# A change to a kernel

A Trainium2 kernel in raw Bass. Each change is traced through the code before it is run; then its result is given, and at the end why.

## The inputs

From the reference program:

~~~python
kernel_name = 'mk_decoder_preln_d1_seqx_r4_23ee3c'
~~~

The reference program's inputs, by name, type and shape:

~~~text
x: float32 [4, 512, 512]
ctx_512: float32 [4, 512, 128]
L0_attn_weight_qkv: float32 [3072, 512]
L0_attn_weight_proj: float32 [512, 2048]
L0_ffn_gate_w: float32 [8, 512]
L0_ffn_w1: float32 [8, 352, 512]
L0_ffn_w2: float32 [8, 352, 512]
L0_ffn_w3: float32 [8, 512, 352]
L0_ffn_sw1: float32 [704, 512]
L0_ffn_sw2: float32 [704, 512]
L0_ffn_sw3: float32 [512, 704]
~~~

## The kernel

This version passes the check below. Parts that the changes do not touch are left out, as marked.

~~~python
from collections import namedtuple
from contextlib import ExitStack
import concourse.bass as bass
from concourse import mybir
P = 128
ALU = mybir.AluOpType
ACT = mybir.ActivationFunctionType
AX_X = mybir.AxisListType.X
F32 = mybir.dt.float32
F32R = mybir.dt.float32r
BF16 = mybir.dt.bfloat16
BATCH, SEQ, HID = 4, 512, 512
TOK_TILES = SEQ // P
TILES = BATCH * TOK_TILES
KC = HID // P
GROUPS, QPG, D = 4, 4, 128
NPROJ = QPG + 2
EPS = 1e-5
MASKED = -3.0e38
LARGEST = 3.4028234e38
ATT_SCALE = float(D) ** -0.5
PROJ_ORDER = [QPG, QPG + 1, 0, 1, 2, 3]
UNITS = QPG * TOK_TILES
N_HEAD = BATCH * QPG
SPLIT_OUT = [9, 11, 13, 15]
EARLY_TILES = 2 * TOK_TILES
LATE_TILES = {}
for batch, steps in ((2, [(0, s) for s in (0, 2, 4, 6, 8, 10, 11, 12, 13, 14, 15)]),
                     (3, [(1, s) for s in (0, 1, 6, 8, 9, 10, 11, 12, 13, 14)] + [(2, 1)])):
    tiles = [batch * TOK_TILES + t for t in range(TOK_TILES)]
    for at, ops in zip(steps, [[("stats", tiles[0])], [("stats", tiles[1])], [("stats", tiles[2])],
                               [("stats", tiles[3]), ("gather", batch)], [("norm", batch)],
                               [("stage", tiles[0])], [("stage", tiles[1])], [("xt", tiles[0]), ("stage", tiles[2])],
                               [("xt", tiles[1]), ("stage", tiles[3])], [("xt", tiles[2])], [("xt", tiles[3])]]):
        LATE_TILES[at] = ops
class Count:
    def __init__(self, sem, start=0):
        self.sem, self.start, self.n = sem, start, 0
    def mark(self, ins):
        ins.then_inc(self.sem, 1)
        self.n += 1
        return self.start + self.n
    def seal(self, eng, ins):
        eng.wait_ge(self.sem, self.mark(ins))
def side_work(b, first, last):
    plan = {1: ["q3"], 7: ["k"], 9: ["v"], 11: ["q0"], 13: ["q1"], 15: ["vt", "q2"]}
    if b == BATCH - 2 and last:
        plan[14], plan[15] = ["q2"], ["vt", "q3"]
    if b == BATCH - 1 and last:
        plan = {18: ["y0"]}
    if b > 0 or not first:
        plan[3], plan[4], plan[5] = ["y0"], ["y1", "y2"], ["y3"]
    return plan
FIRST_TURNS = [("k", 0), ("q", 0), ("q", 1), ("m", 0)]
S_FIRST = 30
START_CHAINS = {(2, 6): [("moments",)], (2, 8): [("roots",)], (3, 1): [("queries",)]}
START_END = {(3, 1): [("first_t", "k", 0)], (3, 2): [("first_t", "q", 0)], (3, 4): [("first_t", "q", 1)],
             (3, 14): [("first_t", "m", 0)]}
for at, us in ((6, (0, 1)), (7, (2, 3)), (8, (4, 5)), (10, (10, 11)), (11, (12, 13)), (12, (14, 15)), (17, (28, 29))):
    START_END[3, at] = [("first_s", u) for u in us]
for at, us in ((9, (6, 7)), (13, (16, 17)), (17, (20, 21))):
# ... lines 62 to 68 stand in the diff
        plan = side_work(b, first, last)
        for s in range(UNITS + (3 if b == BATCH - 1 and last else 0)):
            score, done = b * UNITS + s + 1, b * UNITS + s - 1
            if s < UNITS and score < BATCH * UNITS + (not last):
                ops.append(("score", score))
            if b == 0 and s in SPLIT_OUT:
                ops.append(("split_out", SPLIT_OUT.index(s)))
            if b == BATCH - 1 and 2 <= s < 2 + NPROJ and not last:
                ops.append(("split_in", s - 2))
            ops += [("chain", c, b if (c, s) == ("q3", 1) else (b + 1) % BATCH) for c in plan.get(s, []) if c[0] != "y"]
            ops += [("out", int(c[1]), b if s > UNITS else b - 1) for c in plan.get(s, []) if c[0] == "y"]
            ops += LATE_TILES.get((b, s), []) if first else []
            ops += START_CHAINS.get((b, s), []) if last else []
            if s <= UNITS + 1 and done % TOK_TILES == 0 and (done >= TOK_TILES or not first):
                ops.append(("pv", done // TOK_TILES - 1))
            if s <= UNITS and (done >= 0 or not first):
                ops.append(("turn", done))
            ops += START_END.get((b, s), []) if last else []
    return ops
PROLOGUE = [(0, ()), (1, ()), (2, ()), (3, range(4, EARLY_TILES)), (4, ())]
N_PRE = len(PROLOGUE)
def is_chain(op):
    return op[0] in ("out", "xt") or (op[0] == "chain" and op[1] != "vt")
def is_turn(op):
    return op[0] == "turn" or (op[0] == "chain" and op[1] == "vt")
FIRST, MIDDLE, LAST = (True, False), (False, False), (False, True)
STEPS = {place: attention_steps(*place) for place in (FIRST, MIDDLE, LAST)}
N_CHAIN = sum(map(is_chain, STEPS[MIDDLE]))
N_TURN = sum(map(is_turn, STEPS[MIDDLE]))
LAST_CHAINS = sum(map(is_chain, STEPS[LAST]))
N_UNIT, N_QKV, N_SPLIT = BATCH * UNITS, BATCH * NPROJ, NPROJ + QPG
assert N_CHAIN % 2 == 0 and N_TURN % 2 == 0 and N_HEAD % 2 == 0
N_LATE = TILES - EARLY_TILES
def walk(place):
    c, t, k = (TOK_TILES - N_LATE, 1, 0) if place == FIRST else (0, 0, 0)
    for op in STEPS[place]:
        yield op, c, t, k
        c += is_chain(op)
        t += is_turn(op)
        k += is_chain(op) and op[0] == "chain"
def chains_done(g, c):
    return N_PRE - TOK_TILES + N_LATE + N_CHAIN * g + c + 1
# ... lines 111 to 139 left out
    tiles = slice(first, first + n)
    eng.wait_ge(count.sem, count.start + count.n)
    count.mark(eng.memset(st["nt"][:, tiles], 0.0))
    for t in range(first, first + n):
        ready = count.mark(eng.bn_aggr(st["mv"][:, t, :], st["stats"][:, t, :]))
    eng.wait_ge(count.sem, ready)
    eng.tensor_scalar(st["ve"][:, tiles], st["mv"][:, tiles, 1], EPS, None, ALU.add).then_inc(s_var, 1)
def roots(eng, count, st, first, n, s_pow, pow_value):
    tiles = slice(first, first + n)
    ve, rstd, nt = st["ve"][:, tiles], st["rstd"][:, tiles], st["nt"][:, tiles]
    eng.wait_ge(s_pow, pow_value)
    count.seal(eng, eng.tensor_tensor(nt, rstd, rstd, ALU.mult))
    count.seal(eng, eng.tensor_tensor(nt, nt, ve, ALU.mult))
    count.seal(eng, eng.tensor_scalar(nt, nt, -0.5, 1.5, ALU.mult, ALU.add))
    count.seal(eng, eng.tensor_tensor(rstd, rstd, nt, ALU.mult))
KV, XG, XD = 8, 4, 16
X_SCALE = XD ** -0.5
SLOT = 64
QUERY_AT = [(2, 6), (3, 1), (3, 4), (4, 0)]
X_PART, X_ROWS = 3 * XD, 3 * XD + 2
ITEMS = BATCH * KV
S_UNITS = XG * TOK_TILES
VW = 32
def turns_in(m, k):
    if k == 2 and m + 1 < ITEMS:
        return [("m", m + 1)]
    if k == 4 and m % 2 == 0 and m + 4 < ITEMS:
        return [("q", m // 2 + 2)]
    if k == 4 and m % KV == 1 and m + KV < ITEMS:
        return [("k", m // KV + 1)]
    if k == 6 and m >= 2:
        return [("o", m - 2)]
    return []
END = ITEMS - 1
EARLY_FFN = {(END - 1, 3): [("both", 0)], (END - 1, 5): [("both", 1)], (END, 1): [("both", 2)],
             (END, 3): [("row", t) for t in range(TOK_TILES)],
             (END + 1, 1): [("x", 0)], (END + 1, 3): [("x_low", 0), ("g", 0)]}
def cross_steps(m):
    ops = []
    for k in range(8):
        at = S_FIRST + S_UNITS * m + 2 * k
        units = [("s", n) for n in (at, at + 1) if n < S_UNITS * ITEMS]
        ops += units[0:1]
# ... lines 183 to 190 stand in the diff
        ops += [("f",) + op for op in EARLY_FFN.get((m, k), [])]
        ops.append(("end", k))
    return ops
X_TURNS = FIRST_TURNS + [op[1:] for item in range(ITEMS + 2) for op in cross_steps(item) if op[0] == "t"]
def taken(kind, n):
    return sum(what != "o" for what, _ in X_TURNS[:X_TURNS.index((kind, n)) + 1])
def score_of(u):
    return u // 8 * 2 + u % 2, u % 8 // 2
def block_of(n):
    return n // 8 * 2 + n % 2, n // 2 % TOK_TILES, n ^ 1
def half_of(h, rows):
    return slice(h % 2 * SLOT, h % 2 * SLOT + rows)
EXPERTS, WIDE, SHARED = 8, 352, 704
ROWS = EXPERTS * WIDE + SHARED
PAIR = 2 * P
N_PAIR = 2 * (-(-ROWS // (2 * PAIR)))
ROWS_PAD = N_PAIR * PAIR
KINDS = EXPERTS + 1
PARTS = 3 * KINDS
TOP = 2
N_ROUTED = (TOP * BATCH * SEQ - EXPERTS) // P + EXPERTS
N_SMALL = EXPERTS + 1
N_BIG = (N_ROUTED - N_SMALL) // 2
assert 2 * N_BIG + N_SMALL == N_ROUTED
N_SLOT = N_BIG + N_SMALL
BIG = 2 * P
SORTED = N_ROUTED * P
THRESHOLDS = BATCH * SEQ // BIG
WC = 3
ROWS_LAST = WIDE - 2 * P
TAIL_TILES = 5
HEAD_TILES = TILES - TAIL_TILES
N_Y = HEAD_TILES + N_ROUTED + TAIL_TILES
RING = 3
Y_RING = 4
SMALL_AT = [(2 * i + 1) * N_SLOT // (2 * N_SMALL) for i in range(N_SMALL)]
BIG_AT = [s for s in range(N_SLOT) if s not in SMALL_AT]
COLUMN = {s: n for n, s in enumerate(BIG_AT + SMALL_AT)}
Step = namedtuple("Step", "x load y opens closes")
def ffn_steps():
    steps = [Step(t, n, t, n == 0, n == 1) for n in range(2) for t in range(2)]
    for t in range(2, HEAD_TILES):
        steps += [Step(t, n, t, n == 0, n == 1) for n in range(2)]
    x = HEAD_TILES
    for s in range(N_SLOT):
        for _ in range(2 if COLUMN[s] < N_BIG else 1):
            steps.append(Step(x, 2 + s, x, True, True))
# ... lines 238 to 273 left out
def build(nc, x, ctx_in, w_qkv_t, w_proj_t, gate_t, w1_t, w2_t, w3_t, kinds, out):
# ... lines 275 to 280 left out
    w_v = w_qkv_t.rearrange("(c p) (g n) -> g p c n", p=P, g=GROUPS)
    wo_v = w_proj_t.rearrange("(g h p) n -> g p h n", p=P, g=GROUPS)
    with ExitStack() as whole:
# ... lines 284 to 287 left out
        ps = whole.enter_context(nc.psum_tensor("ps", [P, 8, 512], F32))
# ... lines 289 to 322 left out
        s_res = sem("s_res")
# ... lines 324 to 333 left out
        s_ta = sem("s_ta")
# ... lines 335 to 351 left out
        s_st = sem("s_st")
        s_xe = sem("s_xe")
# ... lines 354 to 391 left out
        XST, XS, XO, XT = 0, 3, 6, 7
# ... lines 393 to 399 left out
        xh = sba("xh", [P, KC, BATCH * SEQ], F32R)
        with ExitStack() as come:
            staged = come.enter_context(nc.sbuf_tensor("staged", [P, KC, BATCH * SEQ], F32))
        xl = sba("xl", [P, KC, BATCH * SEQ], F32R)
        wh = sba("wh", [P, KC, NPROJ * P], F32R)
        woh = sba("woh", [P, QPG, HID], F32R)
        with ExitStack() as come:
            w_raw = come.enter_context(nc.sbuf_tensor("w_raw", [P, KC, NPROJ * P], F32))
            wo_raw = come.enter_context(nc.sbuf_tensor("wo_raw", [P, QPG, HID], F32))
        wl = sba("wl", [P, KC, NPROJ * P], F32R)
        wol = sba("wol", [P, QPG, HID], F32R)
        qh = sba("qh", [P, QPG, SEQ], F32R)
        ql = sba("ql", [P, QPG, SEQ], F32R)
        kh = sba("kh", [P, 2, SEQ], F32R)
        kl = sba("kl", [P, 2, SEQ], F32R)
        v_t = sba("v_t", [P, SEQ])
        vh = sba("vh", [P, 2, TOK_TILES, D], F32R)
        vl = sba("vl", [P, 2, TOK_TILES, D], F32R)
        pth = sba("pth", [P, 4 * TOK_TILES - 3, P], F32R)
        ptl = sba("ptl", [P, 4 * TOK_TILES - 3, P], F32R)
        probs_all = sba("probs", [P, TOK_TILES * (TOK_TILES + 1) // 2 * P])
        probs = [probs_all[:, i * (i + 1) // 2 * P:(i + 1) * (i + 2) // 2 * P] for i in range(TOK_TILES)]
        ah = sba("ah", [P, QPG, SEQ], F32R)
        al = sba("al", [P, QPG, SEQ], F32R)
        mask = sba("mask", [P, SEQ])
        nmax = sba("nmax", [P, 4])
        rsum = sba("rsum", [P, 4])
        rinv = sba("rinv", [P, 4])
        pa.close()
        pb = ExitStack()
        def sbb(name, shape, dt=F32):
            return pb.enter_context(nc.sbuf_tensor(name, shape, dt))
        xn = sbb("xn", [P, TOK_TILES, HID])
        ctx_s = sbb("ctx_s", [P, TOK_TILES, KV * XD])
        ctx_p = sbb("ctx_p", [P, TOK_TILES, KV * XD])
        vx = sbb("vx", [P, 2, KV, TOK_TILES, VW])
        k_raw = sbb("k_raw", [P, SEQ])
        k_hi = sbb("k_hi", [P, SEQ])
        k_lo = sbb("k_lo", [P, SEQ])
        q_raw = sbb("q_raw", [P, SEQ])
        q_hi = sbb("q_hi", [P, SEQ])
        q_lo = sbb("q_lo", [P, SEQ])
        xmax = sbb("xmax", [P, 2, 2, 2, TOK_TILES])
        xm = sbb("xm", [P, 2, 2, 2, 2 * TOK_TILES])
# ... lines 444 to 456 stand in the diff
            return pc.enter_context(nc.sbuf_tensor(name, shape, dt))
        def block_of_weights(n):
            w12h, w3h = sbc(f"w12h{n}", [P, KC, 2, WIDE], F32R), sbc(f"w3h{n}", [P, WC, HID], F32R)
            with ExitStack() as come:
                w12_raw = come.enter_context(nc.sbuf_tensor(f"w12_raw{n}", [P, KC, 2, WIDE], F32))
                w3_raw = come.enter_context(nc.sbuf_tensor(f"w3_raw{n}", [P, WC, HID], F32))
            w12l, w3l = sbc(f"w12l{n}", [P, KC, 2, WIDE], F32R), sbc(f"w3l{n}", [P, WC, HID], F32R)
            return w12_raw, w3_raw, w12h, w12l, w3h, w3l
        pd = ExitStack()
        fn_all = pd.enter_context(nc.sbuf_tensor("fn_all", [P, TILES, HID], F32))
        pd.close()
        weights_2 = block_of_weights(2)
        x_h = sbc("x_h", [P, 2, KC, P], F32R)
        x_l = sbc("x_l", [P, 2, KC, P], F32R)
        xg = sbc("xg", [P, 2, KC, P])
        y_s = sbc("y_s", [P, Y_RING, HID])
        fn = sbc("fn", [P, TAIL_TILES, HID])
        mixed = sbc("mixed", [P, 8, HID])
        hid = sbc("hid", [P, 2, WIDE])
        hh = sbc("hh", [P, 2, WC, P], F32R)
        hl = sbc("hl", [P, 2, WC, P], F32R)
        logit = sbc("logit", [P, TILES, EXPERTS])
        gprob = sbc("gprob", [P, TILES, EXPERTS])
        ghit = sbc("ghit", [P, TILES, EXPERTS])
        gpos = sbc("gpos", [P, TILES, EXPERTS])
        gmax = sbc("gmax", [P, TILES])
        gkey = sbc("gkey", [P, TILES])
        share = sbc("share", [P, TOP, TILES])
        pick = sbc("pick", [P, TOP, TILES, EXPERTS])
        chosen = sbc("chosen", [P, TILES, EXPERTS], BF16)
        place_f = sbc("place_f", [P, TOP, TILES])
        place = sbc("place", [P, TOP, TILES], mybir.dt.int32)
        total = sbc("total", [P, EXPERTS])
        counts_e = sbc("counts_e", [P, 2, EXPERTS])
        ends = sbc("ends", [P, 2, EXPERTS])
        begins = sbc("begins", [P, 2, EXPERTS])
        limit = sbc("limit", [P, EXPERTS])
        shift = sbc("shift", [P, EXPERTS])
        grid = sbc("grid", [P, 2, EXPERTS, EXPERTS])
        grid_s = sbc("grid_s", [P, N_SLOT, EXPERTS])
        grid_b = sbc("grid_b", [P, N_SMALL, EXPERTS])
        slot_f = sbc("slot_f", [P, N_SLOT])
# ... lines 499 to 510 left out
        sbc("behind", [P, 3 * SEQ + 160])
# ... lines 512 to 519 left out
        k_way = nc.dram_tensor("k_way", (2, X_PART, KV, SEQ), F32).ap()
        q_way = nc.dram_tensor("q_way", (2, X_PART, 2 * XG, SEQ), F32).ap()
        m_way = nc.dram_tensor("m_way", (2, 2, 2, 2, SEQ), F32).ap()
        block = whole.enter_context(nc.Block())
        @block.sync
        def _(sp):
# ... lines 526 to 531 left out
            for g in range(GROUPS - 1):
                for n in range(NPROJ):
                    sp.wait_ge(s_g, chains_done(g, last_use(n)))
                    sp.dma_start(w_raw[:, :, columns(n)], w_v[g + 1][:, :, columns(n)]).then_inc(s_wp[n], 16)
                sp.wait_ge(s_g, chains_done(g + 1, TOK_TILES))
                sp.dma_start(wo_raw[:, :, :], wo_v[g + 1]).then_inc(s_wo, 16)
            sp.wait_ge(s_q, N_QKV * GROUPS)
# ... lines 539 to 569 left out
            def take_queries(m):
# ... lines 571 to 573 left out
                for side in range(2):
                    at = m % 2 * XG + side
                    sp.dma_start(q3[side * SLOT:side * SLOT + X_PART, m % 4, :, :],
                                 q_way[m // 2 % 2, :, at:at + 3:2, :]).then_inc(s_xq3[m % 4], 16)
            def move_maxima(m):
                sp.wait_ge(s_ta, taken("m", m))
# ... lines 580 to 589 left out
            for side in range(2):
                sp.dma_start(k3[side * SLOT + X_PART:side * SLOT + X_ROWS, :, :],
                             q3[0:2, 0, 0:1, :].to_broadcast([2, KV, SEQ])).then_inc(s_one, 16)
# ... lines 593 to 637 left out
            for m in range(ITEMS):
# ... lines 639 to 646 left out
                for kind, n in turns_in(m, 4):
                    if kind == "q":
# ... lines 649 to 698 left out
        def _(pool):
# ... lines 700 to 706 left out
            pool.affine_select(out=mask[:, SEQ - P:], in_=mask[:, SEQ - P:], compare_op=ALU.is_ge, fill=MASKED, base=0,
# ... lines 708 to 715 left out
            pool.wait_ge(s_q, N_QKV * GROUPS)
            one = ones[:, :]
            pool.tensor_tensor(q3[0:2, 0, 0, :].bitcast(F32R), one[0:2].to_broadcast([2, SEQ]), one[0:2].to_broadcast([2, SEQ]), ALU.mult)\
                .then_inc(s_pc, 1)
            def both_parts(raw, hi, lo, s_hi, s_lo, n):
                pool.tensor_tensor(hi[:, :].bitcast(F32R), raw[:, :], one.to_broadcast([P, SEQ]), ALU.mult).then_inc(s_hi, 1)
                pool.wait_ge(s_hi, n + 1)
                pool.tensor_tensor(lo[:, :].bitcast(F32R), raw[:, :], hi[:, :], ALU.subtract).then_inc(s_lo, 1)
            def split_keys(b):
                pool.wait_ge(s_ta, taken("k", b))
# ... lines 726 to 728 left out
            def split_queries(a):
                pool.wait_ge(s_ta, taken("q", a))
# ... lines 731 to 766 left out
            def add_result(n):
                pool.wait_ge(s_od, n + 1)
                at = n % KV * XG * XD
                dst = res[:, :, :].rearrange("p (b t) c -> p b t c", b=BATCH)[:, n // KV, :, at:at + XG * XD]
# ... lines 771 to 779 left out
            def cross(m):
                b, kv = m // KV, m % KV
                if m == KV:
                    pool.wait_ge(s_res, GROUPS * TILES + 1)
# ... lines 784 to 794 left out
                for kind, n in turns_in(m, 4):
                    if kind == "q":
# ... lines 797 to 847 left out
        def _(pe):
# ... lines 849 to 859 left out
            def project(piece, b, bank, low_of=None):
                toks = slice(b * SEQ, (b + 1) * SEQ)
# ... lines 862 to 894 left out
            def chain_taken(g, place, c):
# ... lines 896 to 898 left out
                elif before[0][0][0] == "out":
                    i, b = before[0][0][1:]
                    pe.wait_ge(s_res, TILES * g + b * TOK_TILES + i + 2)
# ... lines 902 to 907 left out
            def turn_up(kind, n):
                if kind == "k":
                    pe.wait_ge(s_cp, n + 1)
                    for i in range(TOK_TILES):
                        ins = turned(pe, ps[:, XT, i * P:(i + 1) * P],
                                     ctx_p[:, i, :], ident[:, :])
                elif kind == "q":
                    pe.wait_ge(s_xn2, TOK_TILES * (n // (KV // 2) + 1))
                    at = n % (KV // 2) * P
                    for i in range(TOK_TILES):
                        ins = turned(pe, ps[:, XT, i * P:(i + 1) * P],
                                     xn[:, i, at:at + P], ident[:, :])
                else:
                    pe.wait_ge(s_ml, n + 1)
                    ins = turned(pe, ps[0:32, XT, 0:P], xm[:, n % 2].rearrange("p s l h -> p (s l h)"), ident[:, :])
                ins.then_inc({"k": s_kt, "q": s_qt, "m": s_mt}[kind], 1)
# ... lines 924 to 932 left out
            def first_score(u, g, place, c):
# ... lines 934 to 939 left out
                if u == 1:
                    pe.wait_ge(s_ta, taken("q", 1))
                if u == 21:
                    pe.wait_ge(s_ta, taken("m", 0))
                score(u, first_bank(u))
            def output(i, bank):
                toks = slice(i * P, (i + 1) * P)
                products(pe, ps[:, bank, :],
                         [(a[:, h, toks], w[:, h, :])
                          for a, w in ((ah, woh), (ah, wol), (al, woh)) for h in range(QPG)]).then_inc(s_g, 1)
            def group(g, place):
                for op, c, t, k in walk(place):
                    if op[0] == "first_t":
# ... lines 953 to 956 left out
                        if op != ("first_t",) + FIRST_TURNS[0]:
                            pe.wait_ge(s_ta, taken(*op[1:]) - 1)
# ... lines 959 to 981 left out
                                                p[:, 4 * j:3 * j + TOK_TILES, :].rearrange("p i n -> p (i n)"),
                                                start=(j == TOK_TILES - 1 and (v, p) == (vh, pth)), stop=True,
                                                skip_group_check=True)
                            if j == TOK_TILES // 2 and place == LAST:
                                for u in START_MID.get(op[1], ()):
                                    first_score(u, g, place, c)
                        pv.then_inc(s_pv, 1)
                    elif op[0] == "out":
                        i, b = op[1:]
                        if i == 0:
                            pe.wait_ge(s_al, N_HEAD * g + QPG * (b + 1))
                            pe.wait_ge(s_wl, N_SPLIT * g + (N_SPLIT if b >= 0 else 0))
                            if place == LAST and b == BATCH - 1:
                                pe.wait_ge(s_xmax, LATE_FIRST)
                        chain_taken(g, place, c)
                        if place == LAST and b == BATCH - 2 and c % 2:
                            pe.wait_ge(s_ta, taken("q", int(i == TOK_TILES - 1)))
                        output(i, XO if place == LAST and b == BATCH - 1 else G_BANK + c % 2)
                    elif op[0] == "xt":
                        pe.wait_ge(s_xn, op[1] + 1)
                        chain_taken(g, place, c)
                        for j in range(KC):
                            ins = turned(pe, ps[:, G_BANK + c % 2, j * P:(j + 1) * P],
                                         staged[:, j, op[1] * P:(op[1] + 1) * P], ident[:, :])
                        ins.then_inc(s_g, 1)
                    elif is_chain(op):
                        n = piece_of(op[1])
                        if place == FIRST and op[1] == "k" and op[2] >= EARLY_TILES // TOK_TILES:
                            pe.wait_ge(s_xl, TOK_TILES * (op[2] + 1))
                        if op[2] == 0:
                            pe.wait_ge(s_wl, N_SPLIT * g + (NPROJ if op[1] == "q3" else N_SPLIT + n + 1))
                        chain_taken(g, place, c)
                        project(n, op[2], c % 2)
                    elif op[0] == "chain":
                        pe.wait_ge(s_q, N_PRE + N_QKV * g + k - 1)
                        pe.wait_ge(s_tl, turns_done(g, t) - 1)
                        turn_v((1 + t) % 2)
            group(0, FIRST)
            for g in range(1, GROUPS - 1):
                group(g, MIDDLE)
            group(GROUPS - 1, LAST)
            def cross(m):
                for op in cross_steps(m):
# ... lines 1025 to 1030 stand in the diff
                            pe.wait_ge(s_ta, taken(*X_TURNS[at - 1]))
                        if kind != "o":
                            turn_up(kind, n)
                        else:
                            pe.wait_ge(s_oe, n + 1)
                            for i in range(TOK_TILES):
                                ins = turned(pe, ps[:, XT, i * P:(i + 1) * P], o_t[:, n % 2, i * P:(i + 1) * P],
                                             ident[:, :])
# ... lines 1039 to 1045 stand in the diff
                        score(u, XS + u % 3)
                    elif op[0] == "st":
                        h, t, n = block_of(op[1])
                        if n == 0:
                            pe.wait_ge(s_m3[m % 2], 32 * (m // 2 + 1))
                        n += S_UNITS * m
                        if n >= 3:
                            pe.wait_ge(s_xe, n - 2)
                        rows = half_of(h, X_ROWS)
                        pe.matmul(ps[:, XST + n % 3, :], k3[rows, m % KV, t * P:(t + 1) * P].bitcast(F32R),
                                  q3[rows, m % 4, h // 2, :].bitcast(F32R), start=True, stop=True).then_inc(s_st, 1)
                    elif op[:2] == ("f", "g"):
                        turn_for_logits(op[2])
                    elif op[:2] == ("f", "x"):
                        turn_x(op[2])
                    elif op[0] == "pv":
                        j, n = op[1], m - 1
# ... lines 1063 to 1075 stand in the diff
            def bank_of_turn(kind, n):
                at = TURNS.index((kind, n))
                if at == 0:
                    pe.wait_ge(s_xmax, S_UNITS * ITEMS)
                if at >= 2:
                    before, m = TURNS[at - 2]
                    pe.wait_ge(s_gh if before == "g" else s_fl, m + 1)
                return TURN + at % 2
            def turn_row(bank, src):
                for c in range(KC):
                    ins = turned(pe, ps[:, bank, c * P:(c + 1) * P], src[:, c * P:(c + 1) * P], ident[:, :])
                return ins
            def turn_for_logits(t):
                pe.wait_ge(s_fn, t + 1)
                turn_row(bank_of_turn("g", t), fn_all[:, t, :]).then_inc(s_gt, 1)
            def turn_x(n):
                bank = bank_of_turn("x", n)
                if routed(n) is not None:
                    q = routed(n)
                    pe.wait_ge(s_xr[q % 4], 16 * (q // 4) + 16)
                    src = mixed[:, q % 4, :]
                elif n < HEAD_TILES:
                    pe.wait_ge(s_fn, n + 1)
                    src = fn_all[:, n, :]
                else:
                    pe.wait_ge(s_fn, TILES + TAIL_TILES)
                    src = fn[:, tile_of(n) - HEAD_TILES, :]
                turn_row(bank, src).then_inc(s_ft, 1)
            def logits(t):
                pe.wait_ge(s_gh, t + 1)
                if t == 0:
                    pe.wait_ge(s_gw, 16)
                for c in range(KC):
                    ins = pe.matmul(gate_ps[:, t, :], xg[:, t % 2, c, :], gate_s[:, c, :], start=(c == 0), stop=True,
                                    skip_group_check=True)
                ins.then_inc(s_lg, 1)
            def ranks():
                pe.wait_ge(s_pick, 1)
                every = chosen[:, :, :].rearrange("p t e -> p (t e)")
                pe.matmul(rank_ps[:, 0:EXPERTS * TILES], before_t[:, :], every, start=True, stop=True)
                for n in range(1, TILES + 1):
                    ins = pe.matmul(rank_ps[:, EXPERTS * n:], ones_b[:, :], every[:, 0:EXPERTS * (TILES + 1 - n)],
                                    start=False, stop=True, skip_group_check=True)
# ... lines 1119 to 1145 left out
            def results(i):
# ... lines 1147 to 1155 left out
                for a, w in ((hh, w3h), (hh, w3l), (hl, w3h)):
                    for k in range(WC):
                        rows = P if k + 1 < WC else ROWS_LAST
                        pairs.append((a[0:rows, i % 2, k, :], w[buf][0:rows, k, :]))
# ... lines 1160 to 1188 left out
        def _(act):
# ... lines 1190 to 1210 left out
            def exponentials(g, u):
                w = (u % TOK_TILES + 1) * P
                act.wait_ge(s_max, N_UNIT * g + u + 1)
                act.activation(probs[u % 4][:, 0:w], probs[u % 4][:, 0:w], ACT.Exp, scale=-1.0,
# ... lines 1215 to 1230 left out
            def take_turned(kind, n):
                act.wait_ge({"k": s_kt, "q": s_qt, "m": s_mt}[kind], n + 1)
                if kind == "m":
                    if n >= 2:
                        act.wait_ge(s_ms, 16 * (n - 1))
                    act.copy(m_t[0:32, n % 2, :], ps[0:32, XT, 0:P]).then_inc(s_ta, 1)
                else:
                    if n:
                        act.wait_ge({"k": s_xkl, "q": s_xql}[kind], n)
                    act.copy({"k": k_raw, "q": q_raw}[kind][:, :], ps[:, XT, :]).then_inc(s_ta, 1)
            def group(g, place):
                for op, c, t, k in walk(place):
                    if op[0] == "first_t":
                        take_turned(op[1], op[2])
                    elif op[0] == "score":
                        exponentials(g, op[1])
                    elif op[0] == "split_out":
                        if op[1] == 0:
                            act.wait_ge(s_wo, 16 * g + 16)
                        act.copy(woh[:, op[1], :], wo_raw[:, op[1], :]).then_inc(s_wh, 1)
                    elif op[0] == "split_in":
                        split_in(op[1], 16 * g + 32)
                    elif op[0] == "turn":
                        i = op[1] % TOK_TILES
                        act.wait_ge(s_t, turns_done(g, t))
                        act.copy(pth[:, i:4 * i + 1:3, :],
                                 ps[:, T_BANK + (1 + t) % 2, 0:(i + 1) * P].rearrange("p (j n) -> p j n", n=P))\
                           .then_inc(s_te, 1)
                    elif op[0] == "pv":
                        act.wait_ge(s_pv, N_HEAD * g + op[1] + 1)
                        act.copy(ah[:, op[1] % QPG, :], ps[:, O_BANK + op[1] % 2, :]).then_inc(s_ah, 1)
                    elif op[0] == "xt":
                        act.wait_ge(s_g, chains_done(g, c))
                        high(op[1], G_BANK + c % 2)
                    elif op[0] == "chain" and is_chain(op):
                        act.wait_ge(s_g, chains_done(g, c))
                        take(piece_of(op[1]), op[2], c % 2).then_inc(s_q, 1)
                    elif op[0] == "chain":
                        act.wait_ge(s_t, turns_done(g, t))
                        act.copy(vh[:, op[2] % 2, :, :],
                                 ps[:, T_BANK + (1 + t) % 2, :].rearrange("p (j d) -> p j d", j=TOK_TILES))\
                           .then_inc(s_te, 1)
            group(0, FIRST)
            for g in range(1, GROUPS - 1):
                group(g, MIDDLE)
            group(GROUPS - 1, LAST)
            def cross(m):
                for op in cross_steps(m):
                    if op[0] == "st":
# ... lines 1280 to 1286 stand in the diff
                    elif op[:2] == ("f", "g"):
                        take_for_logits(op[2])
                    elif op[:2] == ("f", "x"):
                        high_x(op[2])
                    elif op == ("pv", TOK_TILES - 1):
                        act.wait_ge(s_xpv, m)
                        act.copy(o_t[:, (m - 1) % 2, :], ps[:, XO, :]).then_inc(s_oe, 1)
            def take_for_logits(t):
                act.wait_ge(s_gt, t + 1)
                if t >= 2:
                    act.wait_ge(s_lg, t - 1)
                act.copy(xg[:, t % 2], ps[:, TURN + TURNS.index(("g", t)) % 2, :].rearrange("p (c n) -> p c n", c=KC))\
                    .then_inc(s_gh, 1)
            def high_x(n):
                act.wait_ge(s_ft, n + 1)
                if n >= 2:
                    act.wait_ge(s_h2, X_LAST[n - 2] + 1)
                act.copy(x_h[:, n % 2], ps[:, TURN + TURNS.index(("x", n)) % 2, :].rearrange("p (c n) -> p c n", c=KC))\
                    .then_inc(s_fh, 1)
            def high_w(which, load):
                buf = load % RING
                act.wait_ge(s_wd[which][buf], 16 * (load // RING) + 16)
                if which < 2:
                    act.copy(w12h[buf][:, :, which, :], w12_raw[buf][:, :, which, :])\
                        .then_inc((s_a1, s_a2)[which], 1)
                else:
                    act.copy(w3h[buf][:, :, :], w3_raw[buf][:, :, :]).then_inc(s_a3, 1)
            def silu(i):
                act.wait_ge(s_h1, i + 1)
                if i >= 2:
                    act.wait_ge(s_ht, i - 1)
                act.activation(hid[:, i % 2, :], ps[:, H1, 0:WIDE], ACT.Silu).then_inc(s_si, 1)
            def high_hidden(i):
                act.wait_ge(s_ht, i + 1)
                if i >= 2:
                    act.wait_ge(s_y, i - 1)
                act.copy(hh[:, i % 2].rearrange("p k n -> p (k n)"), ps[:, HT, 0:WC * P]).then_inc(s_hh, 1)
            def take_result(n):
                q = routed(n)
                act.wait_ge(s_y, X_LAST[n] + 1)
                if q >= Y_RING:
                    act.wait_ge(s_ys[q % Y_RING], 16 * (q // Y_RING))
# ... lines 1329 to 1331 left out
            for i in range(N_FFN):
# ... lines 1333 to 1350 left out
                if i == PICK_STEP:
                    act.wait_ge(s_lb, 1)
                    act.activation(gprob[:, :, :], logit[:, :, :], ACT.Exp).then_inc(s_la, 1)
            high_hidden(N_FFN - 1)
        @block.vector
        def _(dve):
            dve.nop().then_inc(s_res, 1)
# ... lines 1358 to 1399 left out
            def maxima(g, u):
                w = (u % TOK_TILES + 1) * P
                dve.wait_ge(s_s, N_UNIT * g + u + 1)
                dve.tensor_tensor_reduce(probs[u % 4][:, 0:w], ps[:, S_BANK + u % 2, 0:w], mask[:, SEQ - w:],
# ... lines 1404 to 1431 left out
            def query(b, t):
                at = "p (a d j) -> p a j d"
                dve.tensor_scalar(xn[:, t, :].rearrange(at, d=XD, j=2 * XG),
                                  res_b[:, b, t, :].rearrange("p (a j d) -> p a j d", d=XD, j=2 * XG), mv[:, t, 0:1],
# ... lines 1436 to 1457 left out
            def last_turns(place):
                turns = []
                for op, c, t, k in walk(place):
                    if op[0] == "score":
                        turns = []
                    if op[0] == "turn":
                        turns.append((op, t))
                return turns
            def output(tile, bank, ready):
                dve.wait_ge(s_g, ready)
                dve.tensor_tensor(res[:, tile, :], ps[:, bank, :], res[:, tile, :], ALU.add).then_inc(s_res, 1)
            def group(g, place, base):
# ... lines 1470 to 1473 left out
                for op, c, t, k in walk(place):
                    if op[0] == "moments":
                        dve.wait_ge(s_res, TILES * g + TOK_TILES + 1)
# ... lines 1477 to 1479 left out
                    elif op[0] == "queries":
                        dve.wait_ge(s_q, N_QKV * GROUPS)
# ... lines 1482 to 1513 left out
                    if op[0] == "turn":
                        lag.append((op, t))
# ... lines 1516 to 1532 left out
                    elif op[0] == "out":
                        late_out = place == LAST and op[2] == BATCH - 1
                        output(op[2] % BATCH * TOK_TILES + op[1], XO if late_out else G_BANK + c % 2, chains_done(g, c))
                if place == LAST:
                    for turn in lag:
                        low_turned(g, *turn)
                return count.n
            base = count.n
            used = group(0, FIRST, base)
            base += used - N_UNIT
            for g in range(1, GROUPS - 1):
                used = group(g, MIDDLE, N_UNIT * g + base)
            assert used == N_UNIT
            used = group(GROUPS - 1, LAST, N_UNIT * (GROUPS - 1) + base)
            count = Count(s_dve, N_UNIT * (GROUPS - 1) + base + used)
            def norm_piece(b, kv, k):
                if b == BATCH - 1:
                    if 2 <= kv < 5 and k % 2:
                        if k == 1:
                            dve.wait_ge(s_to, KV * (kv - 1))
                        tile_moments(dve, count, res_b[:, kv - 2], norm, (kv - 2) * TOK_TILES, k // 2)
                    if 3 <= kv < 6 and k == 0:
                        gather_moments(dve, count, norm, (kv - 3) * TOK_TILES, TOK_TILES, s_var)
                    if 5 <= kv and k == 0:
                        roots(dve, count, norm, (kv - 5) * TOK_TILES, TOK_TILES, s_pow, 2 * BATCH + kv - 4)
                    return
                if b == 0 and kv == 0 and k % 2:
                    tile_moments(dve, count, res_b[:, 1], norm, 0, k // 2)
                if kv >= TOK_TILES and k == 3 and b + 2 < BATCH:
                    tile_moments(dve, count, res_b[:, b + 2], norm, 0, kv - TOK_TILES)
                if (kv, k) == (1, 0):
                    gather_moments(dve, count, norm, 0, TOK_TILES, s_var)
                if (kv, k) == (2, 0):
                    roots(dve, count, norm, 0, TOK_TILES, s_pow, BATCH + 2 + b)
                if (kv, k) in QUERY_AT:
                    t = QUERY_AT.index((kv, k))
                    if t == 0:
                        dve.wait_ge(s_qt, KV // 2 * (b + 1))
                    query(b + 1, t)
            def divide(n, ready):
                dve.wait_ge(s_dve, ready)
                if n >= 2:
                    dve.wait_ge(s_to, n - 1)
                o = ps[:, XT, :].rearrange("p (g d) -> p g d", d=VW)
                dve.tensor_tensor(xo[:, n % 2], o[:, :, 0:XD],
                                  xrec[:, :].unsqueeze(2).to_broadcast([P, TOK_TILES * XG, XD]), ALU.mult)\
                    .then_inc(s_od, 1)
            def cross(m):
# ... lines 1581 to 1587 stand in the diff
                        divide(*pending)
                        pending = None
                    if op[:2] == ("f", "both"):
                        first_w(op[2])
                    elif op[:2] == ("f", "row"):
                        early_row(op[2])
                    elif op[:2] == ("f", "x_low"):
                        low_x(op[2])
                    if op[0] == "end" and m < ITEMS:
                        norm_piece(m // KV, m % KV, op[1])
                    if op[:2] == ("t", "o"):
                        n = op[2]
                        dve.wait_ge(s_ot, n + 1)
                        o = ps[:, XT, :].rearrange("p (g d) -> p g d", d=VW)
                        pending = n, count.mark(dve.reciprocal(xrec[:, :], o[:, :, XD]))
            def normal_row(dst, t):
                normal(dst, t).then_inc(s_fn, 1)
            def early_row(t):
                if t == 0:
                    dve.wait_ge(s_qt, KV // 2 * BATCH)
                normal_row(fn_all[:, t, :], t)
            def low_x(n):
                dve.wait_ge(s_fh, n + 1)
                dve.tensor_tensor(x_l[:, n % 2], ps[:, TURN + TURNS.index(("x", n)) % 2, :].rearrange("p (c n) -> p c n", c=KC),
                                  x_h[:, n % 2].bitcast(F32), ALU.subtract).then_inc(s_fl, 1)
            def low_w(which, load):
                buf = load % RING
                dve.wait_ge((s_a1, s_a2, s_a3)[which], load + 1)
                if which < 2:
                    lo, hi, raw = w12l[buf][:, :, which, :], w12h[buf][:, :, which, :], w12_raw[buf][:, :, which, :]
                else:
                    lo, hi, raw = w3l[buf][:, :, :], w3h[buf][:, :, :], w3_raw[buf][:, :, :]
                dve.tensor_tensor(lo, raw, hi.bitcast(F32), ALU.subtract).then_inc((s_b1, s_b2, s_b3)[which], 1)
            def first_w(which):
                dve.wait_ge(s_wd[which][0], 16)
                if which < 2:
                    dve.tensor_copy(w12h[0][:, :, which, :], w12_raw[0][:, :, which, :])\
                        .then_inc((s_a1, s_a2)[which], 1)
                else:
                    dve.tensor_copy(w3h[0][:, :, :], w3_raw[0][:, :, :]).then_inc(s_a3, 1)
                low_w(which, 0)
            def gated(i):
                dve.wait_ge(s_h2, i + 1)
# ... lines 1631 to 1760 left out
def kernel(x, ctx_512, L0_attn_weight_qkv, L0_attn_weight_proj, L0_ffn_gate_w, L0_ffn_w1, L0_ffn_w2, L0_ffn_w3,
# ... lines 1762 to 1789 left out
    args = [nc.dram_tensor(f"in_{n}", a.shape, mybir.dt.from_np(a.dtype), kind="ExternalInput").ap()
            for n, a in arrays.items()]
    out = nc.dram_tensor("out", (BATCH, SEQ, HID), F32, kind="ExternalOutput").ap()
# ... lines 1793 to 1795 left out
~~~

## The check

Each version is built for the chip and then run in the instruction-level simulator with its race detector on. The run must end, and the outputs must be finite and agree with the reference within bounds. A version can fail by a data race, a semaphore race, a deadlock, NaN or inf, wrong values, a read of memory that it has not written, or a refusal by the build. The simulator fills memory that was never written with NaN and refuses most reads of bytes that still belong to an earlier tile. The race detector takes semaphore waits and drains, with what follows from them, as order. Queue order serves between TensorE's matmuls and transposes, except in the row-tile case below; on another engine it does not order a compute instruction's write after an earlier compute instruction's read, whatever the distance. It also counts as data races, when nothing orders them, two engines on one PSUM bank and 32-partition quadrant, reads included; two matmuls from different row tiles of one tiling mode into one bank and quadrant; and two Pool instructions in which different Q7 cores both read or both write the same 16 partitions, the cores being counted from each operand's start partition. A wait on an engine's compute instruction covers its earlier compute instructions. Most reads of SBUF or PSUM bytes last written under another tensor's name are refused, padding included.

## Change 1, to the kernel above

~~~diff
--- before.py
+++ after.py
@@ -62,7 +62,7 @@
     START_CHAINS[3, at] = [("first_s", u) for u in us]
 START_MID = {N_HEAD - 3: (8, 9), N_HEAD - 2: (18, 19), N_HEAD - 1: (22, 23, 24, 25, 26, 27)}
 LATE_FIRST, LAST_FIRST = 24, 28
-ITEM_OUTS = {1: 1, 3: 2, 5: 3}
+ITEM_OUTS = {(0, 1): 1, (0, 5): 2, (1, 1): 3}
 def attention_steps(first, last):
     ops = []
     for b in range(BATCH):
@@ -183,8 +183,8 @@
         if m < ITEMS:
             ops += [("st", 2 * k + 1), ("st", 2 * k)]
         ops += units[1:]
-        if m == 0 and k in ITEM_OUTS:
-            ops.append(("out", ITEM_OUTS[k]))
+        if (m, k) in ITEM_OUTS:
+            ops.append(("out", ITEM_OUTS[m, k]))
         ops += [("t",) + turn for turn in turns_in(m, k)]
         if 1 <= m <= ITEMS and k % 2:
             ops.append(("pv", k // 2))
@@ -444,13 +444,16 @@
         m_t = sbb("m_t", [P, 2, P])
         k3 = sbb("k3", [P, KV, SEQ])
         q3 = sbb("q3", [P, 4, 2, SEQ])
-        o_t = sbb("o_t", [P, 2, SEQ])
-        xp_odd = sbb("xp_odd", [P, XG, TOK_TILES, SEQ])
+        xp_0 = sbb("xp_0", [P, TOK_TILES, SEQ])
         xrec = sbb("xrec", [P, TOK_TILES * XG])
         xo = sbb("xo", [P, 2, TOK_TILES * XG, XD])
-        sbb("to_wol_end", [P, 144])
+        sbb("to_woh", [P, 144])
+        xp_2 = sbb("xp_2", [P, TOK_TILES, SEQ])
+        xp_1 = sbb("xp_1", [P, TOK_TILES, SEQ])
+        xp_3 = sbb("xp_3", [P, TOK_TILES, SEQ])
+        o_t = sbb("o_t", [P, 2, SEQ])
         xp_even = sbb("xp_even", [P, XG, TOK_TILES, SEQ])
-        xp = [xp_even, xp_odd]
+        xp = [[xp_even[:, h] for h in range(XG)], [xp_0, xp_1, xp_2, xp_3]]
         pb.close()
         pc = ExitStack()
         def sbc(name, shape, dt=F32):
@@ -1025,6 +1028,8 @@
                     if op[0] == "t":
                         kind, n = op[1:]
                         at = X_TURNS.index((kind, n))
+                        if (kind, n) == ("m", 2):
+                            pe.wait_ge(s_res, GROUPS * TILES + 1)
                         if X_TURNS[at - 1][0] == "o":
                             pe.wait_ge(s_od, X_TURNS[at - 1][1] + 1)
                         else:
@@ -1039,7 +1044,9 @@
                             ins.then_inc(s_ot, 1)
                     elif op[0] == "out":
                         pe.wait_ge(s_res, GROUPS * TILES - TOK_TILES + op[1] + 1)
-                        output(op[1], XO)
+                        if m == 1:
+                            pe.wait_ge(s_ta, taken("q", 2))
+                        output(op[1], XO if m == 0 else XT)
                     elif op[0] == "s":
                         u = op[1]
                         pe.wait_ge(s_xmax, max(S_FIRST, u - 2))
@@ -1063,13 +1070,13 @@
                         if j == 0:
                             pe.wait_ge(s_vx, n // KV + 1)
                             if n == 0:
-                                pe.wait_ge(s_res, GROUPS * TILES + 1)
+                                pe.wait_ge(s_res, GROUPS * TILES)
                             else:
                                 pe.wait_ge(s_oe, n)
                         pe.wait_ge(s_xe, S_UNITS * m - 2 * (TOK_TILES - 1 - j))
                         for h in range(XG):
                             ins = pe.matmul(ps[VW * h:VW * (h + 1), XO, :], vx[:, n // KV % 2, n % KV, j, :],
-                                            xp[n % 2][:, h, j, :], start=(j == 0), stop=(j == TOK_TILES - 1),
+                                            xp[n % 2][h][:, j, :], start=(j == 0), stop=(j == TOK_TILES - 1),
                                             tile_position=(0, VW * h))
                         if j == TOK_TILES - 1:
                             ins.then_inc(s_xpv, 1)
@@ -1280,7 +1287,7 @@
                         h, t, n = block_of(op[1])
                         n += S_UNITS * m
                         act.wait_ge(s_st, n + 1)
-                        act.activation(xp[m % 2][:, h, t, :], ps[:, XST + n % 3, :], ACT.Exp,
+                        act.activation(xp[m % 2][h][:, t, :], ps[:, XST + n % 3, :], ACT.Exp,
                                        scale=X_SCALE).then_inc(s_xe, 1)
                     elif op[0] == "t" and op[1] != "o":
                         take_turned(op[1], op[2])
@@ -1581,7 +1588,8 @@
                 pending = None
                 for op in cross_steps(m):
                     if op[0] == "out":
-                        output(TILES - TOK_TILES + op[1], XO, chains_done(GROUPS - 1, LAST_CHAINS - 1 + op[1]))
+                        output(TILES - TOK_TILES + op[1], XO if m == 0 else XT,
+                               chains_done(GROUPS - 1, LAST_CHAINS - 1 + op[1]))
                     if op[0] == "s":
                         maximum(op[1], XS + op[1] % 3)
                     if op[0] in ("s", "end") and pending is not None:
~~~

### Trace

**Step 1. Hunks, in order.**
- `ITEM_OUTS`: keys become (item, step). Outs 1, 2, 3 sit at (0,1), (0,5), (1,1).
- `cross_steps`: follows the new keys.
- Layout: `xp_odd` is cut into `xp_0..xp_3`; `o_t`, `xrec`, `xo` and the pad move; `xp` becomes a list of lists.
- PE turn: `("m", 2)` gains a wait on `s_res` for `GROUPS * TILES + 1`.
- PE out: at m=1 an `s_ta` wait, and bank `XT` (7) instead of `XO` (6).
- PE pv: the first `s_res` wait falls from 65 to 64; new operand indexing.
- ACT exponential: new output indexing.
- DVE out: bank `XT` at m=1.

**Step 2. Byte layout.** From the start shared by both phases, per partition: `xh` 0-32768, `staged`/`xl` to 65536, `wh` to 77824, `woh` to 86016, `wl` to 98304, `wol` to 106496. Phase b up to `q3`: 8192+2048+2048+8192+12288+128+256+1024+16384+16384 = 66944. The old order then ended at 66944+4096+32768+64+2048+576 = 106496, the end of `wol`, which confirms the base. New: `xp_0` 66944-75136, `xrec` to 75200, `xo` to 77248, pad to 77824, `xp_2` to 86016, `xp_1` to 94208, `xp_3` to 102400, `o_t` to 106496. `xp_even` still starts at 106496, so the total is unchanged.

**Step 3. Are `woh` and `wol` overwritten while out 3 still needs them?** `output` reads `ah`, `al`, `woh`, `wol`. `xp_2` is exactly `woh`; `xp_3` and `o_t` cover `wol`. Out 3 now runs at (1,1). `block_of` gives h = n//8*2 + n%2, so for item 1 steps k=0..3 write h 0 and 1, and k=4..7 write h 2 and 3. At k=0 the targets are `xp_0` (over `wh`) and `xp_1` (over `wl`), both used by projections only, all earlier on PE. At k=4 ACT does `act.wait_ge(s_st, n + 1)` with n=24. That score matmul follows out 3 in the PE queue; the check says a wait on an engine's compute instruction covers its earlier compute instructions, and the Trainium skill's TensorE page says matmuls complete in program order. So the first `xp_2` write is behind out 3's reads. `o_t` is first written at (1,7) after `act.wait_ge(s_xpv, m)`, later still.

**Step 4. Earlier writers of those bytes.** `woh` was written by ACT, the low parts by the split that PE awaits through `s_wl` before using them. PE's `s_st` increments follow those waits, so ACT's later writes are ordered behind them. `xrec` and `xo` over `wh` are first written by DVE after `s_ot`, a PE increment far past the last projection.

**Step 5. Is bank 7 free at (1,1)?** Turns from `turns_in`: (0,2) m1, (0,4) q2, (1,2) m2, (1,4) k1. `X_TURNS` begins k0, q0, q1, m0, m1, q2, so `taken("q", 2)` is 6. PE waits `s_ta` 6 before out 3, meaning ACT has copied q2 out of bank 7. DVE reads bank 7 only after `s_g` for out 3. The next writer is m2, whose new wait asks `s_res` 65. `s_res` starts at 1 by `dve.nop()` and gains one per output, so 65 means all 64 sums are taken. ACT takes m2 only after `s_mt`. The Trainium skill's PSUM page calls for guarding by bank and quadrant; each pair of engines here has such a wait.

**Step 6. Bank 6.** The out waits are 64 - 4 + i + 1: 62 for out 1, 63 for out 2, 64 for out 3. Value 62 means the last batch's out 0 has been added; 63 means out 1. The pv at (1,1) waits 64, which is out 2 added, the last use of bank 6. Out 3 is in bank 7, so the lower number is enough. Its start flags clear bits in bank 6 only, and out 3 shares no zero region with it.

**Step 7. Can the new waits form a cycle?** At (1,1) PE waits `s_res` 64, given by DVE's out 2 at (0,5), itself behind PE's out 2. `s_ta` 6 needs ACT's q2 copy, with `s_xql` 2, which is Pool's split of q1, raw data taken long before. At (1,2) PE waits 65: DVE reaches its out 3 at (1,1) after `maximum` for score units that PE issues before out 3 in the same step. DVE's `norm_piece` at (0,k) handles batch 1 and (1,0) gathers moments; neither needs PE progress beyond (1,1). `chains_done(GROUPS - 1, LAST_CHAINS - 1 + op[1])` still counts outs in order, because no other chain intervenes. The waits are met.

**Step 8. New operands.** `xp_even[:, h]` is [128, 4, 512] and `xp_0` has the same shape, so `[h][:, j, :]` and `[h][:, t, :]` give 512 columns from dim 0 partitions. For item 1, ACT writes each `xp_h` tile under that name before `s_xe`; pv for item n=1 runs at m=2 and waits `s_xe` from 32 - 6 up. With 16 units per item, `s_xe` 26 covers n 16..25, that is t=0 for h=0..3 (the j=0 need; the last such units are 8 and 9). Value 32 covers j=3. Reuse at m=3 follows the pv of m=2 through `s_st`.

**Step 9. Phase c neighbours.** `mixed` is 65536-81920 and now lies over `xp_0`, `xrec`, `xo` and part of `xp_2`; `hid` and `hh` lie over `xp_2` and `xp_1`. `silu` waits `s_h1`, a PE increment after pv. Routed rows in `mixed` depend on gating of final rows, hence on the last `divide`. Bytes around 102400-106496 formerly held `xrec` and `xo`, which outlive `o_t` in the item chain, so order kept for them would cover `o_t` too. The phase c tensors there stand in left-out lines.

**Step 10. Later life of `ah` and `al`.** By the same sums `ah` starts near 159744, beyond `xp_even`. Out 3 reads it about four steps later than an out at (0,5) did. Whatever loads FFN weights above 139264 stands in left-out lines; Pool's printed wait at m == KV is `s_res` 65, which would cover out 3. Nothing printed writes there earlier.

**Step 11. Weighing.** No printed line gives a fault. The riskiest new access is ACT's write of `xp_2` and `xp_3` over `woh` and `wol`; `act.wait_ge(s_st, n + 1)` at step 4 of item 1 closes it. The bank 7 reuse is closed by the two added waits. What remains is the unprinted weight loading against `ah`. The forecast is a pass.

Verdict before the run: it passes the check (chance of passing: 84 in 100).

### Result

The version passed the check. It also gave the right result on a Trainium2 chip.

## Why change 1 passed

A near version failed with a data race:

~~~text
RaceCondition: Single-core race (core 0)
WRITE(xp_odd) without proper synchronization with prior op READ(woh) which is PE instruction #4285, but this WRITE is only synchronized with PE instructions through #4282.
Prior Instruction I-8177 :  PE Matmult wait:S[s_ta]>=6 out=[dt.float32@ps_set+3584:[[4096, 128], [1, 512]]] in=[dt.float32r@woh_set:[[2048, 128], [1, 512]], dt.float32r@ah_set+256:[[2048, 128], [1, 128]]] start_tensor_calc=True stop_tensor_calc=False tile_size=(128, 128) tile_position=(0, 0) 
[cut]
~~~

From that version to this one (the hunks that bear on the fault; 4 others are left out):

~~~diff
--- before.py
+++ after.py
@@ -63,5 +63,5 @@
 START_MID = {N_HEAD - 3: (8, 9), N_HEAD - 2: (18, 19), N_HEAD - 1: (22, 23, 24, 25, 26, 27)}
 LATE_FIRST, LAST_FIRST = 24, 28
-ITEM_OUTS = {(0, 3): 1, (1, 0): 2, (1, 6): 3}
+ITEM_OUTS = {(0, 1): 1, (0, 5): 2, (1, 1): 3}
 def attention_steps(first, last):
     ops = []
@@ -445,11 +445,14 @@
         k3 = sbb("k3", [P, KV, SEQ])
         q3 = sbb("q3", [P, 4, 2, SEQ])
-        o_t = sbb("o_t", [P, 2, SEQ])
-        xp_odd = sbb("xp_odd", [P, XG, TOK_TILES, SEQ])
+        xp_0 = sbb("xp_0", [P, TOK_TILES, SEQ])
         xrec = sbb("xrec", [P, TOK_TILES * XG])
         xo = sbb("xo", [P, 2, TOK_TILES * XG, XD])
-        sbb("to_wol_end", [P, 144])
+        sbb("to_woh", [P, 144])
+        xp_2 = sbb("xp_2", [P, TOK_TILES, SEQ])
+        xp_1 = sbb("xp_1", [P, TOK_TILES, SEQ])
+        xp_3 = sbb("xp_3", [P, TOK_TILES, SEQ])
+        o_t = sbb("o_t", [P, 2, SEQ])
         xp_even = sbb("xp_even", [P, XG, TOK_TILES, SEQ])
-        xp = [xp_even, xp_odd]
+        xp = [[xp_even[:, h] for h in range(XG)], [xp_0, xp_1, xp_2, xp_3]]
         pb.close()
         pc = ExitStack()
@@ -1287,5 +1288,5 @@
                         n += S_UNITS * m
                         act.wait_ge(s_st, n + 1)
-                        act.activation(xp[m % 2][:, h, t, :], ps[:, XST + n % 3, :], ACT.Exp,
+                        act.activation(xp[m % 2][h][:, t, :], ps[:, XST + n % 3, :], ACT.Exp,
                                        scale=X_SCALE).then_inc(s_xe, 1)
                     elif op[0] == "t" and op[1] != "o":
~~~

The danger is item 1's ACT exponentials landing on `woh` and `wol` while a delayed `output` still reads them. The layout and `ITEM_OUTS` together prevent it. `xp_0` and `xp_1`, written at steps 0 to 3, cover only `wh` and `wl`. `xp_2` is exactly `woh`, and `xp_3` with `o_t` covers `wol`. `block_of` first gives h of 2 or 3 at step 4, three steps after out 3 at `(1, 1)`. There `act.wait_ge(s_st, n + 1)` names a PE matmul queued behind out 3, and a wait on an engine's compute instruction covers its earlier compute instructions (the check's stated rule).

The near version kept one `xp_odd`, bytes 71040 to 103808, with out 2 at `(1, 0)`. In that step `("st", 1)` and `("st", 0)` precede the out, so ACT's `s_st` wait does not cover it. `block_of(1)` is h 1, t 0: bytes 79232 to 81280, across `woh` head 0 at 77824 to 79872. The message's read fits out 2: `ah_set+256`, bank 7 at `ps_set+3584`, `s_ta` at 6. The write's own id is cut, so this unit is the likely one. The original kernel was protected by keeping all outs in item 0.

The trace in hindsight. The forecast was right. Step 3 decided it: heads 0 and 1 fall on `wh` and `wl`, heads 2 and 3 wait for a matmul behind out 3. The near message shows that very hazard. One sentence is too wide: step 9 says that the bytes around 102400-106496 formerly held `xrec` and `xo`, but those filled only 103808 to 105920, and 102400 to 103808 were the tail of `xp_odd`, so order kept for `xrec` and `xo` does not speak for that part of `o_t`. Recounted and holding: the offsets 66944, 77824, 86016 and 106496, `taken("q", 2)` as 6, the out waits 62, 63 and 64, `s_xe` 26 to 32, and `ah` at 159744.

Steps 9 and 10 rested on left-out lines: the `s_h1` producer, the `mixed` loads, the FFN weight loads and the tensors near 102400. The pass, in the simulator and on the chip, settles these for this version.

To carry over. When a compute instruction's late read moves past the start of a phase whose buffers reuse its operand's bytes, compute the overlap per slice, and check that each overlapping write waits, directly or through another engine, on the reading instruction itself or a compute instruction queued after it on its engine (or is ordered behind it by an explicit drain), not only on one issued just before it in the same step.
